# A change to a kernel

A Trainium2 kernel in raw Bass. Each change is traced through the code before it is run; then its result is given, and at the end why.

## The inputs

From the reference program:

~~~python
kernel_name = 'mk_xattn_ffn_d1_seqx_r4_9196b7'
~~~

The reference program's inputs, by name, type and shape:

~~~text
x: float32 [4, 512, 512]
ctx_1024: float32 [4, 512, 256]
L0_xattn_in_proj_w: float32 [512, 256]
L0_xattn_conv_w: float32 [512, 1, 4]
L0_xattn_conv_b: float32 [512]
L0_xattn_x_proj_w: float32 [48, 512]
L0_xattn_dt_proj_w: float32 [512, 16]
L0_xattn_dt_proj_b: float32 [512]
L0_xattn_A_log: float32 [512, 16]
L0_xattn_D: float32 [512]
L0_ffn_gate_w: float32 [16, 512]
L0_ffn_w_gate_up: float32 [16, 512, 704]
L0_ffn_w_down: float32 [16, 352, 512]
L0_ffn_shared_gate_up: float32 [512, 1408]
L0_ffn_shared_down: float32 [704, 512]
~~~

## The kernel

This version passes the check below. Parts that the changes do not touch are left out, as marked.

~~~python
import concourse.bass as bass
from concourse import mybir
from contextlib import ExitStack
F32 = mybir.dt.float32
I32 = mybir.dt.int32
U32 = mybir.dt.uint32
F32R = mybir.dt.float32r
ALU = mybir.AluOpType
ACT = mybir.ActivationFunctionType
AX = mybir.AxisListType
P = 128
B, L = 4, 512
DM, H = 256, 512
DT, NE = H // P, 16
NS, RK = 16, 16
NX = RK + 1 + 2 * NS
I = 352
IT = [(0, 128), (128, 128), (256, 96)]
KH = H // P
T = B * L
NT = T // P
TB = L // P
K = 2
UNITS = T * K // P + NE - 1
SPARE = 2 * P
EPS = 1e-5
GRP = 4
NG = NS // GRP
STEPS = DT * NS
RING_H, RING_G, RING_P = 3, 6, 2
POOL_N = (1, 5, 9, 13)
DVE_N = tuple(n for n in range(NS) if n not in POOL_N)
ORDER = (0, 2, 3, 1, 4, 6, 7, 5, 8, 10, 11, 9, 12, 14, 15, 13)
NV, NP = len(DVE_N), len(POOL_N)
SKIP_AT, DU_AT = 8, 2
EXPS_AT, SOFT_AT, LOGS_AT, GAP_AT, CLEAR_AT = (3, 4, 5, 6), (5, 6, 7, 8), 8, (10, 11, 12, 13), 10
RSTD_AFTER = 1
BEYOND = 2240
SWISH_AFTER = 1
SPLIT = 10
PE_AT = (1, 1, 2, 4, 4, 4, 4, 5, 5, 5, 6, 8, 8, 8, 8, 9, 10)
LATE_AT = (0, 0, 0, 0, 1, 2, 3, 4, 5, 6, 6, 6, 6, 6, 6, 6, 6)
XN_TURN_AT = (12, 9)
GATE_AT, HT_AT, XN_AT, XNT_AT = 9, 4, (14, 10), (15, 15)
TAKE_AT, LOGITS_AT, GATED_AT, HIDDEN_AT, STATS_AT, ADD_AT = 2, 5, 4, (12, 15), (8, 1), 15
def last_in_bank(k):
    if k >= RING_H:
        return k - RING_H
    return max(m for m in range(STEPS) if m % RING_H == k) - STEPS
def by_vector(n):
    return sum(m < n for m in DVE_N)
def by_pool(n):
    return sum(m < n for m in POOL_N)
def program(nc, x, ctxT, inT, convw, convb, xpT, dtT, dtb, alog, dskip, gateT, wgu, wdn, sgu, sdn, out):
    bc_d = nc.dram_tensor("bc_scratch", [B, 2 * NS, L], F32, kind="Internal").ap()
    u_d = nc.dram_tensor("u_scratch", [B, P, DT, L], F32, kind="Internal").ap()
    dt_d = nc.dram_tensor("dt_scratch", [B, P, DT, L], F32, kind="Internal").ap()
    sz_d = nc.dram_tensor("silu_z_scratch", [B, P, DT, L], F32, kind="Internal").ap()
    x1_d = nc.dram_tensor("x1_scratch", [T, H], F32, kind="Internal").ap()
    xn_d = nc.dram_tensor("xn_scratch", [T + SPARE, H], F32, kind="Internal").ap()
    def batch_rows(t, b):
        return t[bass.ds(b * L, L), :].rearrange("(t p) h -> p t h", p=P)
    with ExitStack() as stack:
        def sb(name, shape, dt=F32):
            return stack.enter_context(nc.sbuf_tensor(name, shape, dt))
        def sem(name):
            return stack.enter_context(nc.semaphore(name))
        bank = [stack.enter_context(nc.psum_tensor(f"bank{i}", [P, 512], F32)) for i in range(8)]
        XIN, XDB, DTP = bank[0:2], bank[2], bank[4:8]
        SZT = ((bank[3], bank[3], bank[2], bank[3]), (bank[3], bank[2], bank[3], bank[2]))
        HS, Y, GU, YO, TP = bank[0:3], bank[3], bank[4:6], bank[6], bank[7]
        G, U = GU
        LG = YO[:, 0:NE]
        RANK, TOT, TABLE = bank[0], bank[3], bank[7]
        TX, TH, ROUNDED = bank[3], bank[7], bank[0:3]
# ... lines 76 to 92 left out
        def psb(name, shape, dt=F32):
            return pre.enter_context(nc.sbuf_tensor(name, shape, dt))
# ... lines 95 to 116 left out
        dbu = scan.enter_context(nc.sbuf_tensor("dbu", [P, NS, L], F32))
        gs = scan.enter_context(nc.sbuf_tensor("gs", [P, RING_G, L], F32))
        scan.close()
        e_dn_hi = sb("e_dn_hi", [P, 2, 3, H], F32R)
        e_dn_lo = sb("e_dn_lo", [P, 2, 3, H], F32R)
# ... lines 122 to 141 left out
        def msb(name, shape, dt=F32):
            return slots.enter_context(nc.sbuf_tensor(name, shape, dt))
# ... lines 144 to 152 left out
        raw = ExitStack()
        e_gu1 = raw.enter_context(nc.sbuf_tensor("e_gu1", [P, KH, 2 * I], F32))
# ... lines 155 to 192 left out
        bcs = both.enter_context(nc.sbuf_tensor("bcs", [P, 2, NS, L], F32))
# ... lines 194 to 202 left out
        e_gu = [sb("e_gu0", [P, KH, 2 * I]), e_gu1]
        e_dn = sb("e_dn", [P, 3, H])
        e_gu_hi = sb("e_gu_hi", [P, 2, KH, 2 * I], F32R)
        e_gu_lo = sb("e_gu_lo", [P, 2, KH, 2 * I], F32R)
        e_hT_hi = sb("e_hT_hi", [P, 3, P], F32R)
        e_hT_lo = sb("e_hT_lo", [P, 3, P], F32R)
        names = """in_loaded conv_loaded const_loaded weights_loaded ctx_loaded z0_loaded z1_loaded consts_made tables_made
# ... lines 210 to 219 left out
            gx0_loaded gx1_loaded ex_ready exT_copied eg_ready eu_ready esg_ready eh_ready ehT_ready ehT_copied
            ey_ready ey_taken scattered tstat_done route_step idx_step waits_passed""".split()
        s = {n: sem(n) for n in names}
        (in_loaded, conv_loaded, const_loaded, weights_loaded, ctx_loaded, z0_loaded, z1_loaded, consts_made, tables_made,
# ... lines 224 to 234 left out
        at = names.index("w_ready")
# ... lines 236 to 242 left out
        gu_loaded, gate_split, gu_split, dn_loaded, dn_split = (s["gu0_loaded"], s["gu1_loaded"]), s["gate_split"], s["gu_split"], s["dn_loaded"], s["dn_split"]
        rounded_done, lo_done, xT_split, eu_taken, hT_split = s["rounded_done"], s["lo_done"], s["xT_split"], s["e_taken"], s["hT_split"]
        gx_loaded = [s["gx0_loaded"], s["gx1_loaded"]]
        (gidx_ready, w_copied) = s["gidx_ready"], s["w_copied"]
        at = names.index("ex_ready")
        (ex_ready, exT_copied, eg_ready, eu_ready, esg_ready, eh_ready, ehT_ready, ehT_copied,
         ey_ready, ey_taken, scattered, tstat_done, route_step, idx_step, waits_passed) = [s[n] for n in names[at:at + 15]]
        block = stack.enter_context(nc.Block())
        def held(eng):
            eng.sem_inc(waits_passed)
        def from_one(eng, count):
            eng.sem_inc(count, 1)
        def wait(eng, sem_, count):
            if count > 0:
                eng.wait_ge(sem_, count)
        @block.sync
        def _(sp):
            for count in (out_stored, xn0_stored, xn1_stored):
                from_one(sp, count)
            def load_ctx(b):
                wait(sp, xin_ready, (b - 1) * DT)
                sp.dma_start(p_ctx[b % 2][:], ctxT[b:b + 1].rearrange("a (t p) l -> p (a t) l", p=P)).then_inc(ctx_loaded, 16)
            def load_x(b):
                wait(sp, z_turned, (b - 1) * TB)
                sp.dma_start(p_x[b % 2][:], batch_rows(x, b)).then_inc(z_loaded[b % 2], 16)
            def dt_store(b):
                sp.wait_ge(dt_ready, b * DT + DT)
                sp.dma_start(dt_d[b:b + 1].rearrange("a p t l -> p (a t) l"), p_dt[:]).then_inc(dt_stored, 16)
            def sz_store(b):
                sp.wait_ge(sz_ready, b * TB + TB)
                sp.dma_start(sz_d[b:b + 1].rearrange("a p t l -> p (a t) l"), p_sz[:]).then_inc(sz_stored, 16)
            def u_store(b):
                sp.wait_ge(u_ready, b * DT + DT)
                sp.dma_start(u_d[b:b + 1].rearrange("a p t l -> p (a t) l"), p_u[:]).then_inc(u_stored, 16)
            def bc_store(b):
                sp.wait_ge(xd_copied, b + 1)
                sp.dma_start(bc_d[b:b + 1].rearrange("a n l -> (a n) l"), p_xd[RK + 1:NX, :]).then_inc(bc_stored, 16)
            def load_bc(b, g, which):
                dst, row, done = ((Bs, 0, b_loaded), (Cs, NS, c_loaded))[which]
                src = bc_d[bass.ds(b, 1), row + g * GRP:row + (g + 1) * GRP, :].rearrange("a n l -> a (n l)")
                sp.dma_start(dst[:, g * GRP:(g + 1) * GRP, :].rearrange("p n l -> p (n l)"),
                             src.to_broadcast([P, GRP * L])).then_inc(done[g], 16)
            def load_dtu(b, q):
                par = q % 2
                sp.dma_start(m_dt[:, par, :], dt_d[bass.ds(b, 1), :, q, :].rearrange("a p l -> p (a l)")).then_inc(d_loaded[par], 16)
                sp.dma_start(m_u[:, par, :], u_d[bass.ds(b, 1), :, q, :].rearrange("a p l -> p (a l)")).then_inc(u_loaded[par], 16)
            def load_xsz(b, q):
                par = q % 2
                sp.dma_start(m_x[:, par], batch_rows(x, b)[:, :, q * P:(q + 1) * P]).then_inc(x_loaded[par], 16)
                sp.dma_start(m_szT[:, par, :], sz_d[bass.ds(b, 1), :, q, :].rearrange("a p l -> p (a l)")).then_inc(s_loaded[par], 16)
# ... lines 293 to 345 left out
            def x1_store(b, q, i):
                sp.wait_ge(x1_ready, i + 1)
                held(sp)
                sp.dma_start(batch_rows(x1_d, b)[:, :, q * P:(q + 1) * P], m_x[:, q % 2]).then_inc(x1_stored, 16)
            def xt_load(j, jb):
                sp.wait_ge(x1_stored, jb * 16 * DT + 16 * DT)
                sp.dma_start(xt[:, j[1], :], x1_d[bass.ds(j[0] * P, P), :]).then_inc(xt_loaded[j[1]], 16)
            def xn_store(j):
                sp.wait_ge(xn_ready, j[0] + 1)
                sp.dma_start(xn_d[bass.ds(j[0] * P + SPARE, P), :], f_xn[:, j[1] % 2, :]).then_inc(xn_stored[j[1] % 2], 16)
            def out_store(f):
                sp.wait_ge(down_added, 1 + f[0] + 1)
                sp.dma_start(out[bass.ds(f[0] * P, P), :], xt[:, (f[1] + 2) % 4, :]).then_inc(out_stored, 16)
# ... lines 359 to 406 left out
            for stored in (u_stored, bc_stored, dt_stored, sz_stored):
                sp.wait_ge(stored, 16 * B)
            slot(0, 3, False)
            with sp.Fori(1, B - 1) as b:
                for q in range(DT):
                    slot(b, q, True)
            for q in range(DT):
                slot(B - 1, q, True, last=True)
            def load_gu(e, ring):
                sp.dma_start(e_gu[ring][:], wgu[bass.ds(e, 1)].rearrange("a (t p) n -> p (a t) n", p=P)).then_inc(gu_loaded[ring], 16)
            def load_dn(e):
                sp.dma_start(e_dn[:, 0:2, :], wdn[bass.ds(e, 1), 0:2 * P, :].rearrange("a (t p) n -> p (a t) n", p=P)).then_inc(dn_loaded, 16)
                sp.dma_start(e_dn[0:IT[2][1], 2, :], wdn[bass.ds(e, 1), 2 * P:I, :].rearrange("a p n -> (a p) n")).then_inc(dn_loaded, 16)
            x1_store(B - 1, DT - 1, B * DT - 1)
            first = NT - TB
            sp.wait_ge(out_stored, 1 + first * 16)
            for q in range(2):
                xt_load((first + q, q), B - 1)
            out_store((first, 0))
            sp.wait_ge(out_stored, 1 + (first + 1) * 16)
            xt_load((first + 2, 2), B - 1)
            xn_store((first, 0))
            out_store((first + 1, 1))
            sp.wait_ge(out_stored, 1 + (first + 2) * 16)
            xt_load((NT - 1, TB - 1), B - 1)
            sp.wait_ge(ymm_done, B * STEPS)
            load_gu(0, 0)
            load_dn(0)
            for q in range(1, TB):
                xn_store((first + q, q))
            for f in range(first + 2, NT + 1):
                out_store((f, f % TB))
            def next_expert(e, ring):
                if not (isinstance(e, int) and e == 1):
                    sp.wait_ge(gu_split, e - 1)
                    held(sp)
                load_gu(e, ring)
                sp.wait_ge(dn_split, e)
                held(sp)
                load_dn(e)
            sp.wait_ge(tables_ready, 1)
            next_expert(1, 1)
            out_store((NT + 1, 1))
            with sp.Fori(1, NE // 2) as r:
                for ring in range(2):
                    next_expert(r * 2 + ring, ring)
# ... lines 453 to 456 left out
        def _(pe):
# ... lines 458 to 461 left out
            def x_in(b, q):
                if q == 0:
                    pe.wait_ge(ctx_loaded, b * 16 + 16)
                wait(pe, conv_done, b * DT + q - 1)
                for t in range(2):
                    last = mm(XIN[q % 2][:], p_in[:, t, q * P:(q + 1) * P], p_ctx[b % 2][:, t, :], start=t == 0, stop=t == 1)
                last.then_inc(xin_ready, 1)
            def z_turn(b, q):
                pe.wait_ge(z_norm, b * TB + q + 1)
                final = b == B - 1
                if q == 0:
                    wait(pe, sz_ready, b * TB)
                elif q == (1 if final else 2):
                    pe.wait_ge(xd_copied, b + (not final))
                else:
                    pe.wait_ge(sz_ready, b * TB + ((0, 1, 0, 2), (0, 0, 1, 2))[final][q])
                for t in range(TB):
                    last = nc.tensor.transpose(SZT[final][q][:, t * P:(t + 1) * P], p_x[b % 2][:, q, t * P:(t + 1) * P], ident[:])
                last.then_inc(z_turned, 1)
            def x_dbl(b):
                wait(pe, sz_ready, b * TB + TB * (b == B - 1))
                for q in range(DT):
                    pe.wait_ge(u_ready, b * DT + q + 1)
                    last = mm(XDB[0:NX, :], p_xp[:, q, :], p_u[:, q, :], start=q == 0, stop=q == DT - 1)
                last.then_inc(xd_ready, 1)
            def dt_in(b, q):
                pe.wait_ge(xd_copied, b + 1)
                wait(pe, dt_ready, (b - 1) * DT + q + 1)
                mm(DTP[q][:], p_dtw[:, q * P:(q + 1) * P], p_xd[0:RK + 1, :], start=True, stop=True).then_inc(dtp_ready, 1)
# ... lines 491 to 516 left out
            def add_turned(tile, first, final):
                for t in range(TB):
                    last = mm(Y[:, t * P:(t + 1) * P], tile[:, t * P:(t + 1) * P], ident[:], is_transpose=True,
                              start=first and t == 0, stop=final and t == TB - 1)
                return last
            def y_sum(b, q, m):
# ... lines 523 to 531 left out
                else:
                    pe.wait_ge(g_ready, i * NV + by_vector(n) + 1)
                    tile = gs[:, (q * NV + by_vector(n)) % RING_G, :]
                add_turned(tile, m == 0, m == NS - 1).then_inc(ymm_done, 1)
            def xn_turn(j, x1_count):
                pe.wait_ge(xn_ready, j[0] + 1)
                pe.wait_ge(x1_ready, x1_count)
                pe.wait_ge(xnT_copied, 1 + j[0])
                for t in range(KH):
                    last = nc.tensor.transpose(TP[:, t * P:(t + 1) * P], f_xn[:, j[1] % 2, t * P:(t + 1) * P], ident[:])
                last.then_inc(xnT_ready, 1)
            def router(f, copied, added):
                pe.wait_ge(xnT_copied, 1 + copied)
                pe.wait_ge(down_added, 1 + added)
                pe.wait_ge(lg_copied, 1 + f[0])
                for t in range(KH):
                    last = mm(LG, f_xnT[:, (f[1] + 3) % 4, t * P:(t + 1) * P], c_gate[:, t, :], start=t == 0, stop=t == KH - 1)
                last.then_inc(lg_ready, 1)
            def shared(f, routed, residual=False):
                at = (f[1] + 2) % 4
                lhs = [f_xnT[:, at, t * P:(t + 1) * P] for t in range(KH)]
                def rows_in(c, half):
                    dst, off, done = GU[c], half * 2 * I + c * I, (gate_ready, up_ready)[half]
                    def piece(ts):
                        if ts[0] == 0 and half == 0:
                            if not (isinstance(f[0], int) and f[0] == 0):
                                pe.wait_ge(hT_copied, 2 * f[0] + c)
                            if not (isinstance(f[0], int) and f[0] == 0):
                                pe.wait_ge(xnT_copied, f[0])
                        elif ts[0] == 0:
                            pe.wait_ge(sg_ready, 2 * f[0] + c + 1)
                        for t in ts:
                            last = mm(dst[:, 0:I], lhs[t], ws_gu[:, t, off:off + I], start=t == 0, stop=t == KH - 1)
                        if ts[-1] == KH - 1:
                            last.then_inc(done, 1)
                    return [lambda: piece([0, 1]), lambda: piece([2, 3])]
                def turn(c):
                    pe.wait_ge(h_ready, 1 + 2 * f[0] + c + 1)
                    for t, (r, n) in enumerate(IT):
                        last = nc.tensor.transpose(GU[c][0:n, t * P:(t + 1) * P], f_h[:, c, r:r + n], ident[:])
                    last.then_inc(hT_ready, 1)
# ... lines 573 to 612 left out
            with pe.Fori(1, B) as b:
                for q in range(DT):
                    slot(b, q, True)
            def whole(f, routed):
                for piece in shared(f, routed):
                    piece()
# ... lines 619 to 641 left out
            def x_turn(k, par, loads):
                pe.wait_ge(gx_loaded[par], loads)
                pe.wait_ge(exT_copied, k)
                for t in range(KH):
                    last = nc.tensor.transpose(TX[:, t * P:(t + 1) * P], e_x[:, par, t * P:(t + 1) * P], ident[:])
                last.then_inc(ex_ready, 1)
            def expert_of(k):
                e = pe.value_load(t_expi[0:1, bass.ds(k, 1)], min_val=0, max_val=NE - 1)
                return e, e % 2
            def in_parts(dst, lhs, rhs, first, final):
                (a_hi, a_lo), (w_hi, w_lo) = lhs, rhs
                mm(dst, a_hi, w_hi, start=first, stop=False)
                mm(dst, a_hi, w_lo, start=False, stop=False)
                return mm(dst, a_lo, w_hi, start=False, stop=final)
            def up(k, par, half, e, ring):
                if half == 0:
                    pe.wait_ge(xT_split, k + 1)
                pe.wait_ge((gate_split, gu_split)[half], e + 1)
                dst, done, free = ((G, eg_ready, esg_ready), (U, eu_ready, eu_taken))[half]
                pe.wait_ge(free, k)
                for t in range(KH):
                    w = [a[:, bass.ds(ring, 1), t, half * I:(half + 1) * I].rearrange("p a n -> p (a n)") for a in (e_gu_hi, e_gu_lo)]
                    rows = [a[:, par, t * P:(t + 1) * P] for a in (e_xT_hi, e_xT_lo)]
                    last = in_parts(dst[:, 0:I], rows, w, t == 0, t == KH - 1)
                last.then_inc(done, 1)
            def h_turn(k):
                pe.wait_ge(eh_ready, k + 1)
                pe.wait_ge(ehT_copied, k)
                for t in range(3):
                    last = nc.tensor.transpose(TH[:, t * P:(t + 1) * P], e_h[:, t * P:(t + 1) * P], ident[:])
                last.then_inc(ehT_ready, 1)
            def down(k, e, ring):
                pe.wait_ge(hT_split, k + 1)
                pe.wait_ge(dn_split, e + 1)
                pe.wait_ge(ey_taken, 1 + k)
                for t in range(3):
                    n = IT[t][1]
                    w = [a[0:n, bass.ds(ring, 1), t, :].rearrange("p a n -> p (a n)") for a in (e_dn_hi, e_dn_lo)]
                    last = in_parts(YO[:], [a[0:n, t, :] for a in (e_hT_hi, e_hT_lo)], w, t == 0, t == 2)
                last.then_inc(ey_ready, 1)
            rest = shared((NT + 1, 1), NT + 1)
            for piece in rest[:SPLIT - 2]:
# ... lines 684 to 714 left out
        def _(act):
# ... lines 716 to 719 left out
            def conv_first(b, q):
                act.wait_ge(xin_ready, b * DT + q + 1)
                f(p_acc[:, q, :], XIN[q % 2][:], ACT.Identity, scale=c_conv[:, q, 3:4], bias=c_convb[:, q:q + 1]).then_inc(acc_ready, 1)
            def conv_again(b, q):
                act.wait_ge(u_ready, (b - 1) * DT + q + 1)
                conv_first(b, q)
            def silu_u(b):
                wait(act, u_stored, b * 16)
                for q in range(DT):
                    act.wait_ge(conv_done, b * DT + q + 1)
                    f(p_u[:, q, :], p_acc[:, q, :], ACT.Silu).then_inc(u_ready, 1)
            def silu_z(b, q):
                if q == 0:
                    wait(act, sz_stored, b * 16)
                act.wait_ge(z_turned, b * TB + q + 1)
                f(p_sz[:, q, :], SZT[b == B - 1][q][:], ACT.Silu).then_inc(sz_ready, 1)
            def xd_copy(b):
                act.wait_ge(xd_ready, b + 1)
                wait(act, bc_stored, b * 16)
                f(p_xd[:], XDB[0:NX, :], ACT.Identity, bias=ident[0:NX, RK:RK + 1]).then_inc(xd_copied, 1)
            def exps(b, q):
                act.wait_ge(dtp_ready, b * DT + q + 1)
                wait(act, gap_ready, (b - 1) * DT + q + 1)
                f(p_e[:, q, :], DTP[q][:], ACT.Abs).then_inc(abs_done, 1)
                act.wait_ge(abs_done, b * DT + q + 1)
                f(p_e[:, q, :], p_e[:, q, :], ACT.Exp, scale=-1.0).then_inc(e_ready, 1)
            def logs(b):
                for q in range(DT):
                    act.wait_ge(wm_ready, b * DT + q + 1)
                    f(p_e[:, q, :], DTP[q][:], ACT.Ln, bias=1.0).then_inc(ln_ready, 1)
# ... lines 750 to 773 left out
            def decay(b, q, n):
                k = q * NS + n
                if not (isinstance(b, int) and b == 0 and k < RING_H):
                    m = last_in_bank(k)
                    if m % NS in POOL_N:
                        act.wait_ge(scan_done, b * STEPS + m + 1)
                    else:
                        act.wait_ge(g_ready, (b * DT + m // NS) * NV + by_vector(m % NS) + 1)
# ... lines 782 to 786 left out
            def skip(b, q):
                i = b * DT + q
                act.wait_ge(u_loaded[q % 2], b * 32 + (q // 2) * 16 + 16)
                if not (isinstance(i, int) and i == 0):
                    act.wait_ge(ymm_done, (i - 1) * NS + SKIP_AT + 1)
                f(m_du[:], m_u[:, q % 2, :], ACT.Identity, scale=c_d[:, q:q + 1], bias=zero[:]).then_inc(du_ready, 1)
            def gate(fx, c):
                act.wait_ge(gate_ready, 2 * fx[0] + c + 1)
                act.wait_ge(h_ready, 1 + 2 * fx[0])
                f(f_sg[:, c, :], GU[c][:, 0:I], ACT.Tanh, scale=0.5)
                f(f_g[:, c, :], GU[c][:, 0:I], ACT.Copy, scale=0.5).then_inc(sg_ready, 1)
                act.wait_ge(sg_ready, 2 * fx[0] + c + 1)
                f(f_sg[:, c, :], f_sg[:, c, :], ACT.Identity, bias=1.0).then_inc(raised, 1)
            def hT_copy(fx, c):
                act.wait_ge(hT_ready, 1 + 2 * fx[0] + c + 1)
                act.wait_ge(down_ready, 1 + fx[0])
                f(f_hT[:, c, 0:2, :], GU[c][:, 0:2 * P].rearrange("p (t j) -> p t j", t=2), ACT.Copy)
                f(f_hT[0:96, c, 2, :], GU[c][0:96, 2 * P:3 * P], ACT.Copy).then_inc(hT_copied, 1)
            def xn(j, stored):
                act.wait_ge(norm_ready, j[0] + 1)
                act.wait_ge(xn_stored[j[1] % 2], 1 + stored)
                act.wait_ge(xnT_ready, 1 + j[0] - (isinstance(j[0], int) and j[0] > 0))
                f(f_xn[:, j[1] % 2, :], xt[:, j[1], :], ACT.Identity, scale=f_rs[:, j[1]:j[1] + 1], bias=f_nm[:, j[1]:j[1] + 1]).then_inc(xn_ready, 1)
            def xnT_copy(j, past):
                act.wait_ge(xnT_ready, 1 + j[0] + 1)
                act.wait_ge(down_ready, 1 + past)
                f(f_xnT[:, j[1], :], TP[:], ACT.Copy).then_inc(xnT_copied, 1)
            def lg_copy(fx):
                act.wait_ge(lg_ready, fx[0] + 1)
                f(logits[:, bass.ds(fx[0], 1), :].rearrange("p a e -> p (a e)"), LG, ACT.Copy).then_inc(lg_copied, 1)
            def row_out(fx):
                act.wait_ge(down_ready, 1 + fx[0] + 1)
                f(xt[:, (fx[1] + 2) % 4, :], YO[:], ACT.Copy).then_inc(down_added, 1)
# ... lines 820 to 849 left out
            for q in range(DT):
                slot(0, q, False)
            act.wait_ge(trash_stored, 16 * (SPARE // P))
            with act.Fori(1, B) as b:
                for q in range(DT):
                    slot(b, q, True)
            def whole(fx):
                gate(fx, 0)
                gate(fx, 1)
                hT_copy(fx, 0)
                hT_copy(fx, 1)
            first = NT - TB
            hT_copy((first, 0), 0)
            hT_copy((first, 0), 1)
            def xn_of(q):
                xn((first + q, q), ((first + q) // 2) * 16)
            def xnT_of(q):
                xnT_copy((first + q, q), first + q - 1)
            xn_of(0)
            whole((first + 1, 1))
            xnT_of(0)
            xn_of(1)
            lg_copy((first, 0))
            xnT_of(1)
            xn_of(2)
            lg_copy((first + 1, 1))
            xnT_of(2)
            xn_of(3)
            lg_copy((first + 2, 2))
            whole((first + 2, 2))
            xnT_of(3)
            lg_copy((NT - 1, TB - 1))
            lg_copy((NT, 0))
            act.wait_ge(rt_max, 1)
            f(r_e[:], r_e[:], ACT.Exp).then_inc(rt_exp, 1)
            whole((first + 3, 3))
            whole((NT, 0))
            gate((NT + 1, 1), 0)
            gate((NT + 1, 1), 1)
            def x_copy(k, par):
                act.wait_ge(ex_ready, k + 1)
                if k:
                    act.wait_ge(xT_split, k)
                if k > 1:
                    act.wait_ge(eu_ready, 1 + k - 1)
                f(e_xT[:], TX[:], ACT.Copy)
                f(e_xT_hi[:, par, :], TX[:], ACT.Copy).then_inc(exT_copied, 1)
            def gate_of(k):
                act.wait_ge(eg_ready, k + 1)
                if k:
                    act.wait_ge(eh_ready, k)
                f(e_sg[:], G[:, 0:I], ACT.Silu).then_inc(esg_ready, 1)
            def up_of(k):
                act.wait_ge(eu_ready, 1 + k + 1)
                f(e_u[:], U[:, 0:I], ACT.Copy).then_inc(eu_taken, 1)
            def h_copy(k):
                act.wait_ge(ehT_ready, k + 1)
                if k:
                    act.wait_ge(hT_split, k)
                act.wait_ge(ey_ready, 1 + k)
                src = TH[:, 0:3 * P].rearrange("p (t j) -> p t j", j=P)
                f(e_hT[:], src, ACT.Copy)
                f(e_hT_hi[:], src, ACT.Copy).then_inc(ehT_copied, 1)
            def weigh(k, par):
                act.wait_ge(ey_ready, 1 + k + 1)
                if k > 1:
                    act.wait_ge(scattered, (k - 1) * 16)
                f(e_y[:, par, :], YO[:], ACT.Identity, scale=t_w[:, k:k + 1], bias=zero[:]).then_inc(ey_taken, 1)
            def step(k, par):
                if k < UNITS - 1:
                    x_copy(k + 1, 1 - par)
                gate_of(k)
                if k > 1:
                    weigh(k - 2, par)
                if k:
                    h_copy(k - 1)
                up_of(k)
# ... lines 927 to 936 left out
        def _(pool):
# ... lines 938 to 952 left out
            def normalise(b):
                pool.wait_ge(z_var, b + 1)
                g.tensor_tensor(p_rs[:], p_ve[:], halves[:], ALU.pow).then_inc(z_rstd, 1)
                pool.wait_ge(z_rstd, b + 1)
                for q in range(TB):
                    row = p_x[b % 2][:, q, :]
                    g.tensor_scalar(row, row, p_mv[:, q, 0:1], p_rs[:, q:q + 1], ALU.subtract, ALU.mult).then_inc(z_norm, 1)
            for b in range(B):
                normalise(b)
            def slot(b, q, rows):
# ... lines 963 to 969 left out
                for gr in range(NG):
                    if isinstance(i, int) and i == 0:
                        for done, count in (((xin_ready, B * DT),), ((u_ready, B * DT),), ((u_stored, 16 * B), (xd_ready, B)), ((sz_stored, 16 * B),))[gr]:
                            pool.wait_ge(done, count)
                    else:
                        times_c(*((b, q - 1) if q else (b - 1, DT - 1)), POOL_N[gr])
# ... lines 976 to 987 left out
            def times_c(b, q, n):
                i, at = b * DT + q, by_pool(n)
                pool.wait_ge(scan_done, i * NS + n + 1)
                pool.wait_ge(c_loaded[n // GRP], b * 16 + 16)
                if not (isinstance(i, int) and i == 0 and at < RING_P):
                    j, m = (i, POOL_N[at - RING_P]) if at >= RING_P else (i - 1, POOL_N[at - RING_P + NP])
                    pool.wait_ge(ymm_done, j * NS + ORDER.index(m) + 1)
                g.tensor_tensor(g_p[:, at % RING_P, :], h_p[:, at % RING_P, :], Cs[:, n, :], ALU.mult).then_inc(gp_ready, 1)
            def swish(f):
                for c in range(2):
                    pool.wait_ge(raised, 2 * f[0] + c + 1)
                    g.tensor_tensor(f_sg[:, c, :], f_sg[:, c, :], f_g[:, c, :], ALU.mult).then_inc(swish_ready, 1)
            def rstd(j):
                pool.wait_ge(var_ready, j[0] + 1)
                at = j[1]
                g.tensor_tensor(f_rs[:, at:at + 1], f_ve[:, at:at + 1], halves[:, 0:1], ALU.pow).then_inc(rstd_ready, 1)
                pool.wait_ge(rstd_ready, j[0] + 1)
                held(pool)
                g.tensor_scalar(f_nm[:, at:at + 1], f_mv[:, at, 0:1], f_rs[:, at:at + 1], -1.0, ALU.mult, ALU.mult).then_inc(norm_ready, 1)
# ... lines 1007 to 1026 left out
            def gather(k):
                par = k % 2
                if k > 1:
                    pool.wait_ge(ex_ready, k - 1)
                    pool.wait_ge(gx_loaded[par], k // 2 * 16)
                pool.indirect_dma_start(e_x[:, par, :], None, xn_d, bass.IndirectOffsetOnAxis(ap=t_tok[:, k:k + 1], axis=0)).then_inc(gx_loaded[par], 16)
            def split_rows(k):
                par = k % 2
                pool.wait_ge(exT_copied, k + 1)
                g.tensor_tensor(e_xT_lo[:, par, :], e_xT[:], e_xT_hi[:, par, :].bitcast(F32), ALU.subtract).then_inc(xT_split, 1)
            def hidden_of(k):
                pool.wait_ge(esg_ready, k + 1)
                pool.wait_ge(eu_taken, k + 1)
                if k:
                    pool.wait_ge(ehT_ready, k)
                g.tensor_tensor(e_h[:, 0:I], e_sg[:], e_u[:], ALU.mult).then_inc(eh_ready, 1)
            def split_hidden(k):
                pool.wait_ge(ehT_copied, k + 1)
                g.tensor_tensor(e_hT_lo[:], e_hT[:], e_hT_hi[:].bitcast(F32), ALU.subtract).then_inc(hT_split, 1)
            def scatter(k):
                if k:
                    pool.wait_ge(scattered, k * 16)
                pool.wait_ge(ey_taken, 1 + k + 1)
                pool.indirect_dma_start(out, bass.IndirectOffsetOnAxis(ap=t_tok[:, k:k + 1], axis=0), e_y[:, k % 2, :], None,
                                        compute_op=ALU.add).then_inc(scattered, 16)
            gather(0)
            gather(1)
            g.memset(e_h[:, I:3 * P], 0.0)
            split_rows(0)
            gather(2)
            pool.wait_ge(out_stored, 1 + 16 * (NT + 2))
            for k in range(UNITS):
                if k < UNITS - 1:
                    split_rows(k + 1)
                if k + 3 < UNITS:
                    gather(k + 3)
                if k:
                    split_hidden(k - 1)
                hidden_of(k)
                if k > 1:
                    scatter(k - 2)
            scatter(UNITS - 2)
            split_hidden(UNITS - 1)
            scatter(UNITS - 1)
            pool.wait_ge(scattered, 16 * UNITS)
        @block.vector
        def _(dve):
            v = nc.vector
            for count in (h_ready, down_added, ey_taken):
                from_one(dve, count)
            dve.wait_ge(conv_loaded, 16 * 2)
            def z_stats(b):
                dve.wait_ge(z_loaded[b % 2], b // 2 * 16 + 16)
                for t in range(TB):
                    last = v.bn_stats(p_st[:, t, :], p_x[b % 2][:, t, :])
                last.then_inc(zstat_done, 1)
                dve.wait_ge(zstat_done, b * 2 + 1)
                wait(dve, z_norm, b * TB)
                for t in range(TB):
                    last = v.bn_aggr(p_mv[:, t, :], p_st[:, t, :])
                last.then_inc(zstat_done, 1)
                dve.wait_ge(zstat_done, b * 2 + 2)
                v.tensor_scalar(p_ve[:], p_mv[:, :, 0:2][:, :, 1], EPS, None, ALU.add).then_inc(z_var, 1)
            def taps(b, q):
                dve.wait_ge(acc_ready, b * DT + q + 1)
                for back in range(1, 4):
                    if back > 1:
                        dve.wait_ge(tap_done, (b * DT + q) * 2 + back - 1)
                    a = p_acc[:, q, back:L]
                    ins = v.scalar_tensor_tensor(a, XIN[q % 2][:, 0:L - back], c_conv[:, q, 3 - back:4 - back], a, ALU.mult, ALU.add)
                    ins.then_inc(tap_done if back < 3 else conv_done, 1)
            def soft(b, q):
                dve.wait_ge(e_ready, b * DT + q + 1)
                wait(dve, dt_stored, b * 16)
                v.scalar_tensor_tensor(p_dt[:, q, :], DTP[q][:], 0.0, p_e[:, q, :], ALU.max, ALU.add).then_inc(sum_ready, 1)
                dve.wait_ge(sum_ready, b * DT + q + 1)
                v.tensor_scalar(DTP[q][:], p_e[:, q, :], 1.0, 1.0, ALU.add, ALU.subtract).then_inc(wm_ready, 1)
            def gap(b, q):
                dve.wait_ge(ln_ready, b * DT + q + 1)
                v.tensor_tensor(DTP[q][:], p_e[:, q, :], DTP[q][:], ALU.subtract).then_inc(gap_ready, 1)
            def total(b, q):
                dve.wait_ge(gap_ready, b * DT + q + 1)
                v.scalar_tensor_tensor(p_dt[:, q, :], DTP[q][:], 0.0, p_dt[:, q, :], ALU.min, ALU.add).then_inc(dt_ready, 1)
# ... lines 1110 to 1115 left out
            for b in range(B - 1):
# ... lines 1117 to 1122 left out
                if b == 0:
                    dve.wait_ge(a_exp, 1)
                    v.tensor_scalar(c_a[:], c_a[:], -1.0, None, ALU.mult).then_inc(a_ready, 1)
                if b + 2 < B:
                    z_stats(b + 2)
# ... lines 1128 to 1131 left out
            def scan(b, q, n):
                k = q * NS + n
                if n % GRP == 0:
                    dve.wait_ge(dbu_ready, (b * DT + q) * NG + n // GRP + 1)
                dve.wait_ge(exp_done, b * STEPS + k + 1)
                h = HS[k % RING_H][:]
                to = h
# ... lines 1139 to 1144 left out
            def times_c(b, q, n):
                k, i, at = q * NS + n, b * DT + q, by_vector(n)
                dve.wait_ge(scan_done, b * STEPS + k + 1)
                if n % GRP == 0:
                    dve.wait_ge(c_loaded[n // GRP], b * 16 + 16)
                if isinstance(i, int) and i == 0 and at < RING_G:
                    dve.wait_ge(z_turned, TB * (B - 1))
                    dve.wait_ge(dtp_ready, DT * (B if at >= RING_G - 2 else B - 1))
                else:
                    j, m = (i, DVE_N[at - RING_G]) if at >= RING_G else (i - 1, DVE_N[at - RING_G + NV])
                    dve.wait_ge(ymm_done, j * NS + ORDER.index(m) + 1)
                v.tensor_tensor(gs[:, (q * NV + at) % RING_G, :], HS[k % RING_H][:], Cs[:, n, :], ALU.mult).then_inc(g_ready, 1)
            def take_y(b, i, q, copied):
                dve.wait_ge(ymm_done, (i + 1) * NS)
                dve.wait_ge(xnT_copied, 1 + copied)
                dve.wait_ge(s_loaded[q % 2], b * 32 + (q // 2) * 16 + 16)
                v.tensor_tensor(TP[:], Y[:], m_szT[:, q % 2, :], ALU.mult).then_inc(y_taken, 1)
            def gated(b, i, q):
                par = q % 2
                dve.wait_ge(y_taken, i + 1)
                dve.wait_ge(x_loaded[par], b * 32 + (q // 2) * 16 + 16)
                v.tensor_tensor(m_x[:, par], m_x[:, par], TP[:].rearrange("p (t j) -> p t j", t=TB), ALU.add).then_inc(x1_ready, 1)
            def stats(j, jb):
                at = j[1]
                dve.wait_ge(xt_loaded[at], jb * 16 + 16)
                v.bn_stats(f_st[:, at, :], xt[:, at, :]).then_inc(tstat_done, 1)
                dve.wait_ge(tstat_done, j[0] * 2 + 1)
                held(dve)
                v.bn_aggr(f_mv[:, at, :], f_st[:, at, :]).then_inc(tstat_done, 1)
                dve.wait_ge(tstat_done, j[0] * 2 + 2)
                v.tensor_scalar(f_ve[:, at:at + 1], f_mv[:, at, 1:2], EPS, None, ALU.add).then_inc(var_ready, 1)
            def hidden(f, c):
                dve.wait_ge(swish_ready, 2 * f[0] + c + 1)
                dve.wait_ge(up_ready, 2 * f[0] + c + 1)
                dve.wait_ge(hT_ready, 1 + 2 * f[0])
                v.tensor_tensor(f_h[:, c, :], f_sg[:, c, :], GU[c][:, 0:I], ALU.mult).then_inc(h_ready, 1)
            def add_shared(f):
                dve.wait_ge(down_ready, 1 + f[0] + 1)
                row = xt[:, (f[1] + 2) % 4, :]
                v.tensor_tensor(row, row, YO[:], ALU.add).then_inc(down_added, 1)
            def clear():
                dve.wait_ge(dt_stored, 16 * B)
                dve.wait_ge(bc_stored, 16 * B)
                v.memset(xt[:, 2:4, :], 0.0)
                v.memset(f_xnT[:, 2:4, :], 0.0).then_inc(dummy_ready, 1)
# ... lines 1190 to 1214 left out
                            elif q == DT - 1:
                                hidden((0, 0), c)
                    if rows:
                        if n == STATS_AT[q > 0]:
                            stats(j, b - 1)
                times_c(b, q, NS - 1)
            for q in range(DT):
                slot(0, q, False)
            with dve.Fori(1, B) as b:
                for q in range(DT):
                    slot(b, q, True)
            take_y(B - 1, B * DT - 1, DT - 1, NT - TB)
            gated(B - 1, B * DT - 1, DT - 1)
            def whole(f):
                for c in range(2):
                    hidden(f, c)
                add_shared(f)
            first = NT - TB
            add_shared((first, 0))
            for q in range(TB - 1):
                stats((first + q, q), B - 1)
            whole((first + 1, 1))
            stats((NT - 1, TB - 1), B - 1)
            whole((first + 2, 2))
            done = [0]
            def link(ins):
                done[0] += 1
                ins.then_inc(route_step, 1)
                dve.wait_ge(route_step, done[0])
            dve.wait_ge(lg_copied, 1 + NT + 1)
            lg = logits[:, 1:NT + 1, :]
            by_tile = [P, NT, NE]
            link(v.reduce_max(r_mx[:], lg, AX.X))
            v.tensor_tensor(r_e[:], lg, r_mx[:].unsqueeze(2).to_broadcast(by_tile), ALU.subtract).then_inc(rt_max, 1)
            dve.wait_ge(rt_exp, 1)
            link(v.reduce_sum(r_sum[:], r_e[:], AX.X))
            link(v.reciprocal(r_inv[:], r_sum[:]))
            link(v.tensor_tensor(r_s[:], r_e[:], r_inv[:].unsqueeze(2).to_broadcast(by_tile), ALU.mult))
            for t in range(NT):
                last = v.max(r_top[:, t, :], r_s[:, t, :])
            link(last)
            for t in range(NT):
# ... lines 1257 to 1300 left out
            link(v.tensor_scalar(r_tok[:, 1, :], r_tok[:, 0, :], part[:], None, ALU.add))
            link(v.tensor_copy(r_tok[:, 0, :], r_tok[:, 1, :]))
            link(v.tensor_tensor(r_tok[:], r_tok[:], r_r[:], ALU.subtract))
            hidden((NT, 0), 1)
            cs = K * NT
            col = lambda a: a[:, :, :].rearrange("p c t -> p (c t)").unsqueeze(2)
            link(v.tensor_tensor(r_ohq, iota_row[:, 0:UNITS].unsqueeze(1).to_broadcast([P, cs, UNITS]),
                                 col(r_q).to_broadcast([P, cs, UNITS]), ALU.is_equal))
            v.tensor_tensor(r_rhs[:, :, 0, :], r_ohq, col(r_tok).to_broadcast([P, cs, UNITS]), ALU.mult)
            link(v.tensor_tensor(r_rhs[:, :, 1, :], r_ohq, col(r_w).to_broadcast([P, cs, UNITS]), ALU.mult))
            for c in range(0, cs, 8):
                v.tensor_tensor(r_ohr[:, c:c + 8, :], iota_row[:].unsqueeze(1).to_broadcast([P, 8, P]),
                                col(r_r)[:, c:c + 8, :].to_broadcast([P, 8, P]), ALU.is_equal).then_inc(rt_oh, 1)
            add_shared((NT, 0))
            dve.wait_ge(rt_table, 1)
            v.tensor_copy(t_w[:, 0:UNITS], TABLE[:, UNITS:2 * UNITS])
            link(v.tensor_scalar(t_tok[:, 0:UNITS], TABLE[:, 0:UNITS], part[:], None, ALU.add))
            v.tensor_copy(t_w[:, UNITS:UNITS + 1], part[:]).then_inc(tables_ready, 1)
            PIECES = 2 * KH + 3
            def split(e, ring, end):
                gate, up = [[(P, t, half * I, I) for t in range(KH)] for half in range(2)]
                dn = [(n, t, 0, H) for t, (r, n) in enumerate(IT)]
                at = 0
                for raw, hi, lo, loaded, used, done, pieces in (
                        (e_gu[ring], e_gu_hi, e_gu_lo, gu_loaded[ring], eu_ready, gate_split, gate),
                        (e_gu[ring], e_gu_hi, e_gu_lo, gu_loaded[ring], eu_ready, gu_split, up),
                        (e_dn, e_dn_hi, e_dn_lo, None, ey_ready, dn_split, dn)):
                    def rounded(j):
                        n, t, c, w = pieces[j]
                        if at + j > 2:
                            dve.wait_ge(lo_done, e * PIECES + at + j - 2)
                        v.tensor_copy(ROUNDED[(at + j) % 3][0:n, 0:w].bitcast(F32R), raw[0:n, t, c:c + w]).then_inc(rounded_done, 1)
                    def parts(j):
                        n, t, c, w = pieces[j]
                        hi_part = ROUNDED[(at + j) % 3]
                        dve.wait_ge(rounded_done, e * PIECES + at + j + 1)
                        v.tensor_copy(hi[0:n, ring, t, c:c + w], hi_part[0:n, 0:w].bitcast(F32R))
                        v.tensor_tensor(lo[0:n, ring, t, c:c + w], raw[0:n, t, c:c + w], hi_part[0:n, 0:w], ALU.subtract).then_inc(lo_done, 1)
                    if loaded is None:
                        dve.wait_ge(dn_loaded, (e + 1) * 32)
                    else:
                        dve.wait_ge(loaded, (e - ring) * 8 + 16)
                    rounded(0)
                    if end is not None:
                        dve.wait_ge(used, 1 + end)
                    for j in range(len(pieces)):
                        if j + 1 < len(pieces):
                            rounded(j + 1)
                        parts(j)
                    dve.wait_ge(lo_done, e * PIECES + at + len(pieces))
                    dve.sem_inc(done, 1)
                    at += len(pieces)
            split(0, 0, None)
            whole((NT + 1, 1))
            split(1, 1, None)
            with dve.Fori(1, NE // 2) as r:
                for ring in range(2):
                    e = r * 2 + ring
                    end = dve.value_load(t_end[0:1, bass.ds(e - 2, 1)], min_val=0, max_val=UNITS)
                    split(e, ring, end)
_INS = ["x", "ctxT", "inT", "convw", "convb", "xpT", "dtT", "dtb", "alog", "dskip", "gateT", "wgu", "wdn", "sgu", "sdn"]
def kernel(x, ctx_1024, L0_xattn_in_proj_w, L0_xattn_conv_w, L0_xattn_conv_b, L0_xattn_x_proj_w, L0_xattn_dt_proj_w,
           L0_xattn_dt_proj_b, L0_xattn_A_log, L0_xattn_D, L0_ffn_gate_w, L0_ffn_w_gate_up, L0_ffn_w_down,
           L0_ffn_shared_gate_up, L0_ffn_shared_down):
    import numpy as np
    import concourse.bacc as bacc
    from concourse.bass_utils import run_bass_kernel_spmd as run
    def by_channel(a):
        a = np.asarray(a)
        return a.reshape(DT, P, -1).transpose(1, 0, 2)
    data = {
        "x": np.asarray(x).reshape(T, H), "ctxT": np.asarray(ctx_1024).transpose(0, 2, 1),
        "inT": np.asarray(L0_xattn_in_proj_w).T, "convw": by_channel(L0_xattn_conv_w),
# ... lines 1374 to 1381 left out
    for name in _INS:
        arrays[f"in_{name}"] = np.ascontiguousarray(data[name])
        args.append(nc.dram_tensor(f"in_{name}", list(data[name].shape), F32, kind="ExternalInput").ap())
    out = nc.dram_tensor("out_rows", [T + SPARE, H], F32, kind="ExternalOutput").ap()
# ... lines 1386 to 1389 left out
~~~

## The check

Each version is built for the chip and then run in the instruction-level simulator with its race detector on. The run must end, and the outputs must be finite and agree with the reference within bounds. A version can fail by a data race, a semaphore race, a deadlock, NaN or inf, wrong values, a read of memory that it has not written, or a refusal by the build. The simulator fills memory that was never written with NaN and refuses most reads of bytes that still belong to an earlier tile.

## Change 1, to the kernel above

~~~diff
--- before.py
+++ after.py
@@ -865,8 +865,11 @@
                 xn((first + q, q), ((first + q) // 2) * 16)
             def xnT_of(q):
                 xnT_copy((first + q, q), first + q - 1)
+            gate((first + 1, 1), 0)
+            gate((first + 1, 1), 1)
             xn_of(0)
-            whole((first + 1, 1))
+            hT_copy((first + 1, 1), 0)
+            hT_copy((first + 1, 1), 1)
             xnT_of(0)
             xn_of(1)
             lg_copy((first, 0))
@@ -1065,8 +1068,8 @@
                 hidden_of(k)
                 if k > 1:
                     scatter(k - 2)
+            split_hidden(UNITS - 1)
             scatter(UNITS - 2)
-            split_hidden(UNITS - 1)
             scatter(UNITS - 1)
             pool.wait_ge(scattered, 16 * UNITS)
         @block.vector
@@ -1230,11 +1233,50 @@
                     hidden(f, c)
                 add_shared(f)
             first = NT - TB
+            PIECES = 2 * KH + 3
+            def split(e, ring, end, stages=(0, 1, 2)):
+                gate, up = [[(P, t, half * I, I) for t in range(KH)] for half in range(2)]
+                dn = [(n, t, 0, H) for t, (r, n) in enumerate(IT)]
+                for stage, at, raw, hi, lo, loaded, used, done, pieces in (
+                        (0, 0, e_gu[ring], e_gu_hi, e_gu_lo, gu_loaded[ring], eu_ready, gate_split, gate),
+                        (1, KH, e_gu[ring], e_gu_hi, e_gu_lo, gu_loaded[ring], eu_ready, gu_split, up),
+                        (2, 2 * KH, e_dn, e_dn_hi, e_dn_lo, None, ey_ready, dn_split, dn)):
+                    if stage not in stages:
+                        continue
+                    def rounded(j):
+                        n, t, c, w = pieces[j]
+                        if at + j > 2:
+                            dve.wait_ge(lo_done, e * PIECES + at + j - 2)
+                        v.tensor_copy(ROUNDED[(at + j) % 3][0:n, 0:w].bitcast(F32R), raw[0:n, t, c:c + w]).then_inc(rounded_done, 1)
+                    def parts(j):
+                        n, t, c, w = pieces[j]
+                        hi_part = ROUNDED[(at + j) % 3]
+                        dve.wait_ge(rounded_done, e * PIECES + at + j + 1)
+                        v.tensor_copy(hi[0:n, ring, t, c:c + w], hi_part[0:n, 0:w].bitcast(F32R))
+                        v.tensor_tensor(lo[0:n, ring, t, c:c + w], raw[0:n, t, c:c + w], hi_part[0:n, 0:w], ALU.subtract).then_inc(lo_done, 1)
+                    if loaded is None:
+                        dve.wait_ge(dn_loaded, (e + 1) * 32)
+                    else:
+                        dve.wait_ge(loaded, (e - ring) * 8 + 16)
+                    rounded(0)
+                    if end is not None:
+                        dve.wait_ge(used, 1 + end)
+                    for j in range(len(pieces)):
+                        if j + 1 < len(pieces):
+                            rounded(j + 1)
+                        parts(j)
+                    dve.wait_ge(lo_done, e * PIECES + at + len(pieces))
+                    dve.sem_inc(done, 1)
             add_shared((first, 0))
             for q in range(TB - 1):
                 stats((first + q, q), B - 1)
-            whole((first + 1, 1))
+            for c in range(2):
+                hidden((first + 1, 1), c)
+            split(0, 0, None, (0,))
+            add_shared((first + 1, 1))
+            split(0, 0, None, (1,))
             stats((NT - 1, TB - 1), B - 1)
+            split(0, 0, None, (2,))
             whole((first + 2, 2))
             done = [0]
             def link(ins):
@@ -1316,43 +1358,11 @@
             v.tensor_copy(t_w[:, 0:UNITS], TABLE[:, UNITS:2 * UNITS])
             link(v.tensor_scalar(t_tok[:, 0:UNITS], TABLE[:, 0:UNITS], part[:], None, ALU.add))
             v.tensor_copy(t_w[:, UNITS:UNITS + 1], part[:]).then_inc(tables_ready, 1)
-            PIECES = 2 * KH + 3
-            def split(e, ring, end):
-                gate, up = [[(P, t, half * I, I) for t in range(KH)] for half in range(2)]
-                dn = [(n, t, 0, H) for t, (r, n) in enumerate(IT)]
-                at = 0
-                for raw, hi, lo, loaded, used, done, pieces in (
-                        (e_gu[ring], e_gu_hi, e_gu_lo, gu_loaded[ring], eu_ready, gate_split, gate),
-                        (e_gu[ring], e_gu_hi, e_gu_lo, gu_loaded[ring], eu_ready, gu_split, up),
-                        (e_dn, e_dn_hi, e_dn_lo, None, ey_ready, dn_split, dn)):
-                    def rounded(j):
-                        n, t, c, w = pieces[j]
-                        if at + j > 2:
-                            dve.wait_ge(lo_done, e * PIECES + at + j - 2)
-                        v.tensor_copy(ROUNDED[(at + j) % 3][0:n, 0:w].bitcast(F32R), raw[0:n, t, c:c + w]).then_inc(rounded_done, 1)
-                    def parts(j):
-                        n, t, c, w = pieces[j]
-                        hi_part = ROUNDED[(at + j) % 3]
-                        dve.wait_ge(rounded_done, e * PIECES + at + j + 1)
-                        v.tensor_copy(hi[0:n, ring, t, c:c + w], hi_part[0:n, 0:w].bitcast(F32R))
-                        v.tensor_tensor(lo[0:n, ring, t, c:c + w], raw[0:n, t, c:c + w], hi_part[0:n, 0:w], ALU.subtract).then_inc(lo_done, 1)
-                    if loaded is None:
-                        dve.wait_ge(dn_loaded, (e + 1) * 32)
-                    else:
-                        dve.wait_ge(loaded, (e - ring) * 8 + 16)
-                    rounded(0)
-                    if end is not None:
-                        dve.wait_ge(used, 1 + end)
-                    for j in range(len(pieces)):
-                        if j + 1 < len(pieces):
-                            rounded(j + 1)
-                        parts(j)
-                    dve.wait_ge(lo_done, e * PIECES + at + len(pieces))
-                    dve.sem_inc(done, 1)
-                    at += len(pieces)
-            split(0, 0, None)
-            whole((NT + 1, 1))
-            split(1, 1, None)
+            for c in range(2):
+                hidden((NT + 1, 1), c)
+            split(1, 1, None, (0, 1))
+            add_shared((NT + 1, 1))
+            split(1, 1, None, (2,))
             with dve.Fori(1, NE // 2) as r:
                 for ring in range(2):
                     e = r * 2 + ring
~~~

### Trace

1. The diff, hunk by hunk.
 - ACT tail: `gate((first + 1, 1), 0)` and `gate(..., 1)` move ahead of `xn_of(0)`. The two `hT_copy` calls stay after it. This touches GU banks 4 and 5, f_sg, f_g, f_hT and sg_ready, raised, hT_copied.
 - Pool tail: `split_hidden(UNITS - 1)` moves ahead of `scatter(UNITS - 2)`. This touches e_hT_lo, hT_split and the scatter DMA.
 - DVE, before routing: `split` is defined earlier, with a `stages` argument and explicit `at` values 0, KH, 2*KH. Expert 0's stages 0, 1, 2 now run around `add_shared((first + 1, 1))` and `stats((NT - 1, TB - 1), B - 1)`. They use ROUNDED = banks 0..2, e_gu[0], e_dn, the hi/lo tensors, rounded_done, lo_done, gate_split, gu_split and dn_split.
 - DVE, after tables: the old `split` goes. `whole((NT + 1, 1))` is opened up, with `split(1, 1, None, (0, 1))` before its add_shared and stage 2 after it.

2. Constants. H=512 gives KH=4 and DT=4. T=2048 gives NT=16, and TB=4, so first=12. PIECES = 2*4+3 = 11.

3. Hunk 1: can the ACT gates block? `gate((13,1),c)` waits `gate_ready >= 2*13+c+1`, i.e. 27 and 28, and `h_ready >= 1+26 = 27`. h_ready starts at 1 and hidden adds two per f, so f=0..12 gives 27. It does not need f=13's own hidden. The PE side must deliver gate_ready 27 and 28 without xn of tile 12. The printed `rows_in` waits are `hT_copied >= 2*13+c` and `xnT_copied >= f[0]`, i.e. 13. xnT_copied starts at 1 by the form of `1 + copied`, and tile 12's copy gives the 14th count, so 13 does not need it. For c=1, hT_copied 27 requires hT_copy((12,0),0), which precedes on ACT. The PE tail order is in left-out lines, so whether PE issues tile 12's turn ahead of those pieces is not settled here.

4. Hunk 2: `split_hidden(46)` waits `ehT_copied >= 47`. ACT's h_copy(46) needs ehT_ready 47, `hT_split >= 46` and `ey_ready >= 47`, that is, down of units 0..45. Does any of this need scatter(45)? weigh(k) needs `scattered >= (k-1)*16`, so weigh(46) needs 45*16=720, which is scatters 0..44. Those are issued in the loop (the trip k=46 issues scatter(44)). down(45) needs `ey_taken >= 46`, i.e. weigh(44), which needs only 43 scatters. Nothing before split_hidden(46) needs scatter(45), so this hunk cannot block on the printed lines.

5. Counters in the staged split. Stage 0 does pieces 0..3, stage 1 has at=4 and pieces 4..7, stage 2 has at=8 and pieces 8..10. First trip: rounded(0) has at+j=0 and no lo_done wait. parts(0) waits rounded_done 1. rounded(3) waits `lo_done >= 1`, the reuse of bank 0. Stage 1's rounded(0) waits lo_done 2, and the close waits 8. Last: rounded at index 10 waits lo_done 8, and the close waits 11. Expert 1 starts from 11. The order 0, 1, 2 is kept for both experts, so the semaphore values match the old ones.

6. ROUNDED against earlier users of banks 0..2. HS shares them. `take_y(B - 1, ...)` waits `ymm_done >= 16*16 = 256`, so every last g has been produced before the tail. RANK = bank[0] is used afterwards, and the DVE closes every stage with a lo_done wait before later routing work. The PE's rank matmul wait is in left-out lines.

7. Operand sides. e_gu_hi, e_gu_lo and the e_dn parts are now written before the routing temporaries. The addresses of r_ohr, r_rhs and the others are in left-out lines, so overlap cannot be decided. Writing SBUF from DVE, and 4-byte elements into PSUM, is the same instruction form as before.

8. Who fills e_gu[0] before the new early read? `split(0, 0, None, (0,))` executes `dve.wait_ge(loaded, (e - ring) * 8 + 16)`, which is gu0_loaded >= 16. The first printed producer is `load_gu(0, 0)` on SP. Does SP reach it without something later on DVE? SP's order, unchanged by the diff:
 - `x1_store`, then `sp.wait_ge(out_stored, 1 + first * 16)`, then xt_load of 12 and 13;
 - `out_store((first, 0))`, which waits `down_added >= 1+12+1 = 14`;
 - `sp.wait_ge(out_stored, 1 + (first + 1) * 16)`, xt_load(14), `xn_store((first, 0))`;
 - `out_store((first + 1, 1))`, which waits `down_added >= 1+13+1 = 15`;
 - `sp.wait_ge(out_stored, 1 + (first + 2) * 16)`, i.e. 225, xt_load(15);
 - `sp.wait_ge(ymm_done, B * STEPS)`, and only then `load_gu(0, 0)`.

9. Which increment brings down_added to 15? It begins at 1 through `from_one`. The loop slots b=1..3 with DT=4 cover f=0..11, giving 13. DVE's `add_shared((first, 0))` gives 14. `add_shared((first + 1, 1))` gives 15. The other producer, ACT's `row_out`, has no call in the printed ACT tail: `whole` is two gates and two hT_copies. Cross-check from the end: add_shared for f=12..17 gives 13+6 = 19, and the last store, `out_store((NT + 1, 1))`, waits 1+17+1 = 19. So the count is one per f, with no spare increment.

10. The new DVE order is: add_shared((12,0)) (down_added 14), stats 12, 13, 14, hidden((13,1),0..1), split(0) stage 0 waiting gu0_loaded 16, then add_shared((13,1)). The stats are reachable, because xt_load(14) needs only out_stored 1+13*16 and hence down_added 14. At stage 0 the DVE stands at gu0_loaded >= 16. SP stands at down_added >= 15 inside `out_store((first + 1, 1))`. Each needs what the other has behind its wait. The old code had no such cycle, since split(0) came after all of these add_shared calls.

11. Could the semaphore start higher or be fed from left-out lines? `load_gu` is defined after SP's slots, and its first printed call is the one in step 8. The waits use exact multiples of 16 per load with ring 0 starting at 16, so an earlier unseen increment would have made the passing version's guard on e_gu0 hollow. SP's printed stretch from `def load_gu` to that call is complete. The cycle is therefore closed by printed lines.

12. The remaining place, expert 1: stage 0 waits gu1_loaded 16. `next_expert(1, 1)` issues load_gu(1,1) after tables_ready 1 without a down_added wait of its own, but SP must first pass `out_store` for f up to NT=16, which needs down_added 18. add_shared((16,0)) comes before the tables and supplies it. Then `dn_split >= 1` comes from split 0, and load_dn(1) comes before out_store((17,1)). No cycle arises there.

13. Weighing. The possible overlap of step 7 and the PE order of step 3 are undecided and only possible. The cycle of steps 8 to 10 holds on every schedule and is met right after the scan, before routing: DVE waits for expert 0's gate/up weights, and SP will not issue them until DVE adds shared tile 13. The forecast is a hang.

Verdict before the run: it deadlocks (chance of passing: 2 in 100).

### Result

The version deadlocked.

~~~text
DeadlockException: Deadlock detected!
simulate(): machine quiescent with 19 timeline(s) still parked — deadlock:
  core 0 I-2133: parked on SemWait { wait: SyncWait { sync_type: semaphore, id: 188, ant_name: Some("down_added"), wait_mode: sem_ge_imm, wait_value: Some(15), wait_reg: None }, receive_overhead_ns: 12 }
  core 0 I-4232: parked on SemWait { wait: SyncWait { sync_type: semaphore, id: 177, ant_name: Some("lg_ready"), wait_mode: sem_ge_imm, wait_value: Some(13), wait_reg: None }, receive_overhead_ns: 8 }
  core 0 I-5707: parked on SemWait { wait: SyncWait { sync_type: semaphore, id: 169, ant_name: Some("var_ready"), wait_mode: sem_ge_imm, wait_value: Some(16), wait_reg: None }, receive_overhead_ns: 35 }
  core 0 I-609: parked on SemWait { wait: SyncWait { sync_type: semaphore, id: 188, ant_name: Some("down_added"), wait_mode: sem_ge_imm, wait_value: Some(15), wait_reg: None }, receive_overhead_ns: 0 }
  core 0 I-8038: parked on SemWait { wait: SyncWait { sync_type: semaphore, id: 198, ant_name: Some("gu0_loaded"), wait_mode: sem_ge_imm, wait_value: Some(16), wait_reg: None }, receive_overhead_ns: 7 }
[cut]
~~~

## Trying a fix

Steps 8 to 10 found this fault. The message shows `gu0_loaded` awaited at 16 and two waits for `down_added` at 15, which `add_shared((first + 1, 1))` supplies from behind the first wait. That call must precede stage 0; moving it keeps SP's load order. The message is cut.

~~~diff
--- before.py
+++ after.py
@@ -1273,6 +1273,6 @@
             for c in range(2):
                 hidden((first + 1, 1), c)
+            add_shared((first + 1, 1))
             split(0, 0, None, (0,))
-            add_shared((first + 1, 1))
             split(0, 0, None, (1,))
             stats((NT - 1, TB - 1), B - 1)
~~~

`down_added` reaches 15 before the Vector engine waits for `gu0_loaded`, so SP can store tile 13, load tile 15 and issue both weight loads without anything behind stage 0. Stage order and piece counts stay 4, 8 and 11. The open risk is that expert 0's split parts or banks 0 to 2 meet routing temporaries or the rank matmul in left-out lines. The other reordered parts show no blocking wait, so a pass is more likely. Chance of passing: 77 in 100.

The patched version read memory that it had not written, or went out of bounds.

~~~text
RuntimeError: Attempt to read data for sbuf tensor e_dn_hi (id: 44) accessed memory that's potentially conflicting with
  - dbu (line 117, 
~~~

### A second try, on top of the first

The first fault is gone: the deadlock no longer shows, and another that it hid appears. The message, cut after line 117, refuses a read of `e_dn_hi` over bytes shared with `dbu`. The printed readers are the matmuls of `down`, behind `dn_split`. `split(0, 0, None, (2,))` now writes both expert 0 parts, `e_dn_hi` and `e_dn_lo`, before routing; the passing version writes them after `tables_ready`. A left-out write between the two places likely takes those bytes back. `up`, which PE issues before `down`, reads `e_gu_hi` and `e_gu_lo` and is not named, so stages 0 and 1 may stay. A repair can write the down parts after that stretch. The place after `tables_ready` and ahead of expert 1 keeps the piece order and still supplies `dn_split` 1.

~~~diff
--- before.py
+++ after.py
@@ -1277,5 +1277,4 @@
             split(0, 0, None, (1,))
             stats((NT - 1, TB - 1), B - 1)
-            split(0, 0, None, (2,))
             whole((first + 2, 2))
             done = [0]
@@ -1359,4 +1358,5 @@
             link(v.tensor_scalar(t_tok[:, 0:UNITS], TABLE[:, 0:UNITS], part[:], None, ALU.add))
             v.tensor_copy(t_w[:, UNITS:UNITS + 1], part[:]).then_inc(tables_ready, 1)
+            split(0, 0, None, (2,))
             for c in range(2):
                 hidden((NT + 1, 1), c)
~~~

The down parts are again written where the passing version writes them, so no routing write can follow. Stage 2 keeps indices 8 to 10 and raises `lo_done` to 11 before expert 1 starts. SP needs only `tables_ready` and the early loads before it waits for `dn_split` 1, so no cycle arises. The remaining risk is that stages 0 and 1 disturb banks or routing values in left-out lines, which a comparison of the outputs alone would show. Chance of passing: 80 in 100.

The patched version passed the check.

The run passes with both moves; not run on a chip. Given up: stage 0 ahead of `add_shared((first + 1, 1))`, and expert 0's stage 2 before routing. Not "must": moving SP's loads ahead of the store of tile 13 would also break the first cycle, if their bytes are free by then. "4, 8 and 11" are closing totals; pieces number 4, 4, 3. Not "only": SP also passes stores needing `down_added` 18. Not "alone": the race detector or a refused read could show such a disturbance too. The overwrite and PE's order were guesses at left-out lines; the overwriting instruction may be a printed routing write, since the addresses are left out.

## Why change 1 failed

A wait ends only by increments that can be reached without passing it. Here the consumer of SP's load moved ahead of an add on DVE that SP's own earlier wait needs; before the change `split(0, 0, None)` came after the tables, behind that add.

The second fault has its own rule: parts written into bytes that other tensors use in turn are good only if no other writer comes between their write and their last read. The early stage 2 likely broke it, though the addresses that would show this are in left-out lines; before the change it ran after `tables_ready`.

A chip would be harmed by the cycle too: the Trainium skill's page on debugging hangs lists an unsatisfiable set of semaphore waits as a cause of a kernel hang. Not run there.

The trace in hindsight. The forecast of a hang was right; steps 8 to 10 decided it.

Step 3 stops one call short in "hT_copied 27 requires hT_copy((12,0),0)": that call is needed but not enough. With a start value of 1, which the order in `whole` and the reuse of `GU[c]` imply, 27 means 26 copies, so it is `hT_copy((first, 0), 1)`. That call also precedes the gates, so the conclusion stands. The first message's wait for `lg_ready` 13, likely ACT's `lg_copy((first, 0))`, shows that the moved gates completed.

Step 7's doubt about reused bytes was sound. The first try ended in a refused read of `e_dn_hi`; the patched version passes with stages 0 and 1 before routing and stage 2 after the tables. Which write came between is not settled, since the addresses of the routing tensors are in left-out lines. Step 9's counts for tiles 0..11 and for tile 15 also rested on such lines, backed by the closing wait of 19.

To carry over. When a consumer of a DMA load is moved earlier on one engine, list every wait that the issuing queue passes before that load. Check that none needs an increment which now stands behind the consumer. Then check that the bytes the consumer writes are not used by another tensor before they are read.
